# A change to a kernel

A Trainium2 kernel in raw Bass. Each change is traced through the code before it is run; then its result is given, and at the end why.

## The inputs

The reference program's inputs, by name, type and shape:

~~~text
x: float32 [6250, 256]
src: int32 [200000]
dst: int32 [200000]
edge_attr_128: float32 [200000, 128]
L0_gnn_W_edge: float32 [128, 256]
L0_gnn_b_edge: float32 [256]
L0_gnn_W1: float32 [256, 256]
L0_gnn_b1: float32 [256]
L0_gnn_W2: float32 [256, 256]
L0_gnn_b2: float32 [256]
L0_gnn_eps: float32 []
L0_gnn_gamma: float32 [256]
L0_gnn_beta: float32 [256]
L1_gnn_W: float32 [4, 256, 64]
L1_gnn_att: float32 [4, 128]
~~~

## The kernel

This version passes the check below. Parts that the changes do not touch are left out, as marked.

~~~python
from contextlib import ExitStack
import concourse.bass as bass
from concourse import mybir
ALU = mybir.AluOpType
ACT = mybir.ActivationFunctionType
AX = mybir.AxisListType
F32 = mybir.dt.float32
BF16 = mybir.dt.bfloat16
I32 = mybir.dt.int32
P = 128
NODES = 6250
EDGES = 200000
D = 256
HALF = D // P
EDGE_D = 128
HEADS = 4
HEAD_D = D // HEADS
J = 8
GROUP = P * J
GROUPS = -(-EDGES // GROUP)
EPAD = GROUPS * GROUP
RING = 4
ROUNDS = GROUPS // RING
PAIRS = J // 2
WIN = 128
ROW = D + HEADS
CHUNK = 448
CHUNKS = -(-NODES // CHUNK)
NPAD = CHUNK * CHUNKS
TAIL = NODES - CHUNK * (CHUNKS - 1)
TILES = 4
SUB = CHUNK // TILES
STEPS = CHUNKS // 2
ACC_W = NPAD + WIN
LINE = EPAD // P
# ... lines 36 to 41 left out
FLOOR = -80.0
ES_LIMIT = 19.0
NEG_NEAR = -40.0
# ... lines 45 to 50 stand in the diff
            return ctx.enter_context(nc.sbuf_tensor(name, shape, dt))
        def sem(name):
            return ctx.enter_context(nc.semaphore(name))
        def dram(name, shape, dt=F32):
            return nc.dram_tensor(name, shape, dt).ap()
        z_tab = dram("z_tab", (NPAD, ROW))
        es_tab = dram("es_tab", (NPAD, HEADS))
        ed_tab = dram("ed_tab", (NPAD, HEADS))
        ed_parts = dram("ed_parts", (NPAD + WIN, PARTS * HEADS), BF16)
        score_tab = dram("score_tab", (GROUPS, P, J * HEADS))
# ... lines 61 to 67 stand in the diff
        onehot = sb("onehot", [P, 3, J, WIN])
        idx = sb("idx", [P, RING, J], I32)
        dst_off = sb("dst_off", [P, GROUPS, J])
# ... lines 71 to 74 left out
        hot_t = sb("hot_t", [P, GROUP], BF16)
        ed_win = sb("ed_win", [P, RING, PARTS * HEADS], BF16)
        score = sb("score", [P, 3, J * HEADS])
# ... lines 78 to 84 left out
        part = sb("part", [P, 1])
        ones_row = sb("ones_row", [1, P])
        plan = sb("plan", [1, 3, GROUPS], I32)
        agg_sb = sb("agg_sb", [WIN, ROW])
        expo = sb("expo", [P, RING, J * HEADS])
        iota_i = sb("iota_i", [P, WIN], I32)
        iota = sb("iota", [P, WIN])
# ... lines 92 to 98 stand in the diff
        ln_eps = sb("ln_eps", [P, 1])
        bn_eps = sb("bn_eps", [P, 1])
        stats = sb("stats", [P, HALF, CHUNKS, 6])
# ... lines 102 to 107 left out
        counts = sb("counts", [P, 1])
# ... lines 109 to 122 left out
        early = node_x[:, :, :].rearrange("p k n -> p (k n)")
        dst_raw = early[:, 12 * D:12 * D + GROUPS * J].bitcast(I32)
        firsts = early[:, 20 * D:20 * D + 2 * GROUPS].bitcast(I32).rearrange("p (a n) -> p a n", a=2)
# ... lines 126 to 131 stand in the diff
        ones_bf = onehot[:, 2, 2, 0:P // 2].bitcast(BF16)
        plan_f = early[0:1, 24 * D:24 * D + 3 * GROUPS].rearrange("p (a n) -> p a n", a=3)
        spare = rows[:, :, :, :].rearrange("p r j c -> p (r j c)")
        def halves(ap):
            return ap.rearrange("p (k n) -> p k n", k=HALF)
        def carve(room):
            used = [0]
            def take(*shape):
                size = 1
# ... lines 141 to 181 left out
        psum = ctx.enter_context(nc.psum_tensor("psum", [P, 8, 512], F32))
        banks = [psum[:, n, :] for n in range(8)]
        agg_ps, turn_ps = banks[4], banks[5]
        iota_turn = [banks[n][:, 512 - WIN:512] for n in (6, 7)]
        iota_ps, expo_ps = banks[1][:, 0:WIN], banks[1][:, WIN:WIN + J * HEADS]
# ... lines 187 to 191 left out
        passed = sem("passed")
# ... lines 193 to 195 left out
        class Layer:
            def __init__(self, n):
                s = lambda name: sem(f"{name}{n}")
                self.idx_in = [s(f"idx_in_{u}_") for u in range(RING)]
                self.rows_in = [s(f"rows_in_{u}_") for u in range(RING)]
                self.edge_in = [s(f"edge_in_{u}_") for u in range(RING)]
                self.edge_done, self.summed, self.msg_ready = s("edge_done"), s("summed"), s("msg_ready")
                self.onehot_ready, self.agg_ready, self.agg_copied = s("onehot"), s("agg"), s("aggc")
                self.turned, self.group_done = s("turned"), s("group_done")
                self.x_onehot, self.x_agg, self.x_copied = s("x_onehot"), s("x_agg"), s("x_copied")
                self.x_turned, self.x_added = s("x_turned"), s("x_added")
                self.acc_zero = s("acc_zero")
# ... lines 208 to 213 stand in the diff
        def two(name):
            return [sem(f"{name}{b}_") for b in range(2)]
# ... lines 216 to 218 left out
        l_in = [sem(f"l_in{n}_") for n in range(4)]
        l_zout, l_eout = (two(f"l_{x}") for x in ("zout", "eout"))
# ... lines 221 to 232 left out
        m_last, m_lastT, m_carry, m_carryT = (sem(f"m_{x}") for x in ("last", "lastT", "carry", "carryT"))
# ... lines 234 to 238 left out
        def rounds(eng, body, finish_nodes=None, ends=0, begun=False, peeled=0):
# ... lines 240 to 243 left out
            def end(n):
                return eng.value_load(node_ends[0:1, ends, bass.ds(n, 1)], min_val=0, max_val=ROUNDS - 1)
# ... lines 246 to 255 left out
            with eng.If(chunks > 0):
                with eng.Fori(0, chunks) as c:
                    lo, hi = end(c), end(c + 1)
# ... lines 259 to 261 left out
            lo = end(chunks)
# ... lines 263 to 265 left out
        def last_nodes(eng, finish_nodes, c0):
            with eng.If(c0 < CHUNKS - 1):
                with eng.Fori(c0, CHUNKS - 1) as c:
                    finish_nodes(c, GROUPS)
# ... lines 270 to 275 stand in the diff
            again = int(layer == 1 and not fast)
            def load_ends(i, u, g):
                of_padding = isinstance(g, int) and g == GROUPS
                base = 0 if of_padding else sp.value_load(plan[0:1, 0, bass.ds(g, 1)], min_val=0, max_val=NODES)
                if not (first_round(i) and g < 2):
                    sp.wait_ge(L.spread_hot, g - 1)
                    sp.sem_inc(passed, 1)
                sp.dma_start(dst_t[:, u % 2, :], t["dst_jp"][g].to_broadcast([P, GROUP])).then_inc(L.dst_in[u % 2], 16)
                if not first_round(i):
                    sp.wait_ge(L.edge_done, g - RING + 1)
                sp.sem_inc(passed, 1)
                sp.dma_start(ed_win[:, u, :], ed_parts[bass.ds(base, WIN), :]).then_inc(L.ed_in[u], 16)
            def load_nodes(c, done):
                sp.wait_ge(a_pe1, HALF * c)
                sp.sem_inc(passed, 1)
                sp.dma_start(x_in[0], t["x_t"][:, :, bass.ds(c * CHUNK, CHUNK)]).then_inc(a_in, 16)
# ... lines 292 to 298 stand in the diff
                if layer == 0:
                    sp.wait_ge(L.edge_done, PAIRS * (g - RING + 1))
# ... lines 301 to 317 stand in the diff
        def pass_gathers(pool, L, layer, begun=False):
            table, width = (t["x"], D) if layer == 0 else (z_tab, ROW)
            again = int(layer == 1 and not begun)
            def body(i, u, g):
                if not first_round(i):
                    pool.wait_ge(L.group_done, g - RING + 1)
                    pool.sem_inc(passed, 1)
# ... lines 325 to 331 stand in the diff
            for k in range(HALF):
                last = pe.transpose(turn_ps[:, k * WIN:(k + 1) * WIN], agg_sb[:, k * P:(k + 1) * P],
# ... lines 334 to 337 left out
            last.then_inc(dst_sem, 1)
# ... lines 339 to 361 left out
        def mlp_act(act, bank1, bank2):
            def finish_nodes(c, done):
# ... lines 364 to 369 left out
                for k in range(HALF):
                    ins = act.activation(node_x[:, k, bass.ds(c * CHUNK, CHUNK)], banks[bank2 + k][:, 0:CHUNK],
                                         ACT.Identity, bias=cols[:, 1, k:k + 1])
                ins.then_inc(a_act2, 1)
# ... lines 374 to 417 left out
        def finish_nodes_act(act, group_done):
            def finish_nodes(c, done):
                at = bass.ds(c * CHUNK, CHUNK)
# ... lines 421 to 429 left out
                for s in range(TILES):
                    ins = act.activation(out_c[0:SUB, s, :], out_c[0:SUB, s, :], ACT.Identity,
# ... lines 432 to 443 left out
        def finish_nodes_dve(dve):
            def finish_nodes(c, done):
                at = c if isinstance(c, int) else bass.ds(c, 1)
# ... lines 447 to 485 left out
        def pass_matmuls(pe, L, layer, fast=False):
            finish_nodes = finish_nodes_pe(pe) if layer == 1 else mlp_pe(pe, L.group_done)
            width = D if layer == 0 else ROW
            msgs = PAIRS if layer == 0 else 2
            def edge_products(i, u, g, pairs):
                for q in pairs:
# ... lines 492 to 499 left out
                    last.then_inc(L.edge_done, 1)
            def spread_ed(i, u, g):
                pe.wait_ge(L.spread_hot, g + 1)
                pe.wait_ge(L.ed_in[u % RING], 16 * (i + u // RING) + 16)
                for j in range(J):
# ... lines 505 to 519 stand in the diff
                    pe.wait_ge(L.group_done, g)
                turn(pe, L, L.turned)
            def extras(u, g):
# ... lines 523 to 530 left out
            def body(i, u, g):
                n = g if first_round(i) else RING
                if layer == 0:
                    edge_products(i, u, g, range(PAIRS - 1))
# ... lines 535 to 541 stand in the diff
                    turn_first(g - 1, n == 1)
                if fast and layer == 1:
                    spread_ed(i, u + 1, g + 1)
            if fast and layer == 1:
                spread_ed(0, 0, 0)
# ... lines 547 to 553 stand in the diff
            last_nodes(pe, finish_nodes, c0 if fast else 0)
        def pass_act(act, L, layer, fast=False):
            width = D if layer == 0 else ROW
            def copy_window(dst_sem):
                act.copy(agg_sb[:, 0:width], agg_ps[0:WIN, 0:width]).then_inc(dst_sem, 1)
            def copy_first(g, at_start):
                act.wait_ge(L.agg_ready, g + 1)
# ... lines 561 to 570 left out
            def body(i, u, g):
                start = first_round(i) and g == 0
                if layer == 0:
                    for q in range(PAIRS):
# ... lines 575 to 578 left out
                        act.activation(pair, pair, ACT.Relu).then_inc(L.msg_ready, 1)
                else:
                    if fast:
                        act.wait_ge(L.scored, g + 1)
# ... lines 583 to 599 stand in the diff
            last_nodes(act, finish_nodes, c0 if fast else 0)
        def pass_vector(dve, L, layer, fast=False):
            window_base = dve.alloc_register(f"window_base{layer}{fast}")
            def score_edges(i, u, g):
                js = lambda ap: ap.rearrange("p (j h) -> p j h", j=J)
                parts = banks[0][:, 0:J * PARTS * HEADS].rearrange("p (j q h) -> p j h q", j=J, q=PARTS)
# ... lines 606 to 613 stand in the diff
                dve.drain()
                dve.tensor_scalar(score[:, 2, :], lrelu[:, 0, :], 0.0, NEG_NEAR, ALU.is_equal, ALU.mult)
                dve.tensor_tensor(score[:, 0, :], lrelu[:, 0, :], lrelu[:, 1, :], ALU.subtract)
                dve.drain()
                dve.tensor_tensor(expo[:, u, :], score[:, 0, :], score[:, 2, :], ALU.add).then_inc(L.scored, 1)
            def add_window(base):
                at = bass.ds(base, WIN)
# ... lines 621 to 626 left out
            def make_hot_t(i, u, g):
                dve.wait_ge(L.dst_in[u % 2], 32 * i + 16 * (u // 2) + 16)
                if not (isinstance(g, int) and g == 0):
                    dve.wait_ge(L.edge_done, g)
                for q in range(4):
                    part = slice(q * GROUP // 4, (q + 1) * GROUP // 4)
# ... lines 633 to 659 left out
            def make_onehot(hot, off, dst_sem):
                dve.tensor_tensor(onehot[:, hot, :, :], off.unsqueeze(2).to_broadcast([P, J, WIN]),
                                  iota[:, :].unsqueeze(1).to_broadcast([P, J, WIN]), ALU.is_equal).then_inc(dst_sem, 1)
# ... lines 663 to 666 left out
            def body(i, u, g):
# ... lines 668 to 671 left out
                if layer == 0:
                    dve.wait_ge(L.rows_in[u], 16 * J * (i + 1))
# ... lines 674 to 676 left out
                    def add_edges(q):
                        dve.wait_ge(L.edge_done, PAIRS * g + q + 1)
                        pair = rows[:, u, 2 * q:2 * q + 2, 0:D]
                        dve.tensor_tensor(pair, pair, banks[q][:, :].rearrange("p (j d) -> p j d", j=2),
                                          ALU.add).then_inc(L.summed, 1)
# ... lines 682 to 690 left out
                    add_edges(3)
                else:
                    if fast:
# ... lines 694 to 707 stand in the diff
                    finish((u - 1) % RING, g - 1)
            if fast and layer == 1:
                make_hot_t(0, 0, 0)
# ... lines 711 to 714 left out
        def single0_loads(sp):
            def load_nodes(c, at):
                sp.wait_ge(a_sum, c)
                sp.sem_inc(passed, 1)
                sp.dma_start(x_in[0], t["x_t"][:, :, bass.ds(c * CHUNK, CHUNK)]).then_inc(a_in, 16)
# ... lines 720 to 738 stand in the diff
                if b == 0:
                    pe.wait_ge(layer0.edge_in[u], 16 * i + 16)
                if not (first_round(i) and g == 0):
                    pe.wait_ge(added, 2 * g + b - 1)
                for q in range(2):
                    bank = banks[2 * b + q]
                    pe.matmul(bank[:, 0:2 * D], ones_bf[:, :], bias_rhs[:, :], start=True, stop=False)
                    for h in range(2):
                        j = 4 * b + 2 * q + h
# ... lines 748 to 761 stand in the diff
                pe.wait_ge(layer0.agg_copied, g + 1)
                if not early:
                    pe.wait_ge(layer0.group_done, g - 1)
# ... lines 765 to 768 left out
            def body(i, u, g):
                n = g if first_round(i) else GROUPS
# ... lines 771 to 780 stand in the diff
                for m in range(HALF):
                    for k in range(HALF):
                        last = pe.matmul(banks[2 + m][:, 0:CHUNK], w1[:, k, m * P:(m + 1) * P],
# ... lines 784 to 792 left out
            def finish_nodes(c, at):
                pe.wait_ge(added, 2 * at + 1)
                with pe.If(c > 0):
                    second_product(c - 1)
                pe.wait_ge(added, 2 * at + 2)
# ... lines 798 to 807 left out
            pe.wait_ge(added, 2 * GROUPS - 1)
            with pe.If(c0 > 0):
# ... lines 810 to 835 stand in the diff
                    act.activation(x_in[1][:, k, :], banks[2 + k][:, 0:CHUNK], ACT.Relu,
                                   bias=cols[:, 0, k:k + 1]).then_inc(a_act1, 1)
            before = act.alloc_register("chunk_before")
            def second_bias(c):
                act.wait_ge(a_pe2, c + 1)
                for k in range(HALF):
                    ins = act.activation(node_x[:, k, bass.ds(c * CHUNK, CHUNK)], banks[k][:, 0:CHUNK],
                                         ACT.Identity, bias=cols[:, 1, k:k + 1])
                ins.then_inc(a_act2, 1)
# ... lines 845 to 853 left out
            act.sem_inc(a_act2, 1)
            c0 = rounds(act, body, finish_nodes)
# ... lines 856 to 861 stand in the diff
        def single0_vector(dve):
            def step():
# ... lines 864 to 872 stand in the diff
                dve.tensor_tensor(onehot[:, u % 2, 0:n, :], here.unsqueeze(2).to_broadcast([P, n, WIN]),
                                  iota_turn[(u + 1) % 2].unsqueeze(1).to_broadcast([P, n, WIN]),
                                  ALU.is_equal).then_inc(layer0.onehot_ready, 1)
            def add_window(u, g, halves):
                base = dve.value_load(plan[0:1, 0, bass.ds(g, 1)], min_val=0, max_val=NODES)
                at = bass.ds(base, WIN)
                dve.wait_ge(half_done, halves)
                dve.tensor_tensor(acc[:, :, at], acc[:, :, at],
# ... lines 881 to 887 stand in the diff
                    add_window((u - 3) % RING, g - 3, 2 * g + 1)
                add_edges(i, u, g, 1)
            prev = dve.alloc_register("prev_chunk_single")
            def add_nodes(c):
                chunk = acc[:, :, bass.ds(c * CHUNK, CHUNK)]
                dve.wait_ge(a_in, 16 * c + 16)
                dve.scalar_tensor_tensor(chunk, x_in[0], eps1[:, 0:1], chunk, ALU.mult, ALU.add).then_inc(a_sum, 1)
# ... lines 895 to 898 left out
            def earlier_statistics(c, back):
                with dve.If(c > back - 1):
                    dve.wait_ge(a_act2, c + 2 - back)
                    dve.sem_inc(passed, 1)
# ... lines 903 to 924 left out
        def _(sp):
            for u in range(RING):
                sp.dma_start(idx[:, u, :], t["src_idx"][u]).then_inc(layer0.idx_in[u], 16)
            for out, of in ((wz[:, :, 0:D], t["wz"]), (att[:, 0, :], t["att_src"].to_broadcast([P, D])),
                            (att[:, 1, :], t["att_dst"].to_broadcast([P, D]))):
                sp.dma_start(out, of).then_inc(wz_in, 16)
            for out, of in ((b_edge[:, :], t["b_edge"].to_broadcast([P, D])), (w_edge[:, :], t["w_edge"]),
                            (eps1[:, :], t["eps"].to_broadcast([P, 1]))):
                sp.dma_start(out, of).then_inc(edge_w_in, 16)
            for out, of in ((firsts[:, 0, :], t["first"].to_broadcast([P, GROUPS])),
                            (firsts[:, 1, :], t["last"].to_broadcast([P, GROUPS])),
                            (dst_raw[:, :], t["dst_pm"])):
                sp.dma_start(out, of).then_inc(dst_in, 16)
            for u in range(RING):
                sp.dma_start(edge_in[:, u, :], t["edge_t"][u]).then_inc(layer0.edge_in[u], 16)
            for out, of in ((cols[:, 0, :], t["b1"]), (cols[:, 1, :], t["b2"]),
                            (cols[:, 2, :], t["gamma"]), (cols[:, 3, :], t["beta"]),
                            (w1[:, :, :], t["w1"]), (w2[:, :, :], t["w2"])):
                sp.dma_start(out, of).then_inc(const_in, 16)
            sp.wait_ge(ends_ready, 1)
# ... lines 945 to 950 stand in the diff
            sp.dma_start(ed_parts[NPAD:NPAD + WIN, :], zero_b[:, :]).then_inc(l_tail, 16)
            sp.wait_ge(a_pe1, HALF * CHUNKS)
            def load_x(c):
                if c >= 4:
                    sp.wait_ge(l_res, c - 3)
                sp.sem_inc(passed, 1)
                sp.dma_start(buf_x[c % 4], t["x_t"][:, :, nodes(c)]).then_inc(l_in[c % 4], 16)
            def table_rows(tab, c):
                return tab[nodes(c), :].rearrange("(s p) c -> p s c", s=TILES)
# ... lines 960 to 966 stand in the diff
                    load_x(c + 4)
                sp.wait_ge(l_zc, TILES * (c + 1))
                sp.sem_inc(passed, 1)
                sp.dma_start(table_rows(z_tab, c), z_sb[c % 2][0:SUB, :, 0:ROW]).then_inc(l_zout[c % 2], 16)
                sp.wait_ge(l_split, c + 1)
                sp.sem_inc(passed, 1)
# ... lines 973 to 975 left out
            for b in range(2):
                sp.wait_ge(l_zout[b], 16 * STEPS)
                sp.wait_ge(l_eout[b], 16 * STEPS)
# ... lines 979 to 981 left out
            with sp.If(bounded < 1):
                for u in range(RING):
                    sp.wait_ge(layer1.rows_in[u], 16 * J)
                for tab, lo in ((es_tab, 0), (ed_tab, HEADS)):
                    sp.dma_start(tab.rearrange("(s p) c -> p s c", p=SUB),
                                 score_all[0:SUB, :, lo:lo + HEADS]).then_inc(tabs_out, 16)
                sp.wait_ge(tabs_out, 32)
                with sp.Fori(0, GROUPS // 2) as i:
# ... lines 990 to 994 left out
                    for u in range(2):
                        g = i * 2 + u
                        sp.wait_ge(s_score, g + 1)
                        sp.dma_start(score_tab[g], expo[:, u, :]).then_inc(s_stored[u], 16)
                for u in range(2):
                    sp.wait_ge(s_stored[u], 16 * (GROUPS // 2))
                line = score_tab.rearrange("g p c -> (g p c)").rearrange("(q n) -> q n", q=P)
                sp.dma_start(acc_line(0), line).then_inc(m_in, 16)
# ... lines 1003 to 1012 left out
        def _(pool):
            nc.gpsimd.iota(iota_i[:, :], pattern=[[1, WIN]], base=0, channel_multiplier=0).then_inc(consts, 1)
# ... lines 1015 to 1020 left out
            for u in range(RING):
                pool.wait_ge(layer0.idx_in[u], 16)
# ... lines 1023 to 1032 left out
            for c in range(CHUNKS):
                at = slice(c * TILES, (c + 1) * TILES)
# ... lines 1035 to 1074 left out
        def _(pe):
# ... lines 1076 to 1091 left out
            def turn_nodes(c):
# ... lines 1093 to 1095 left out
                for s in range(TILES):
                    at = slice(c * CHUNK + s * SUB, c * CHUNK + (s + 1) * SUB)
# ... lines 1098 to 1101 left out
            def project(c):
                for s in range(TILES):
                    at = slice(c * CHUNK + s * SUB, c * CHUNK + (s + 1) * SUB)
# ... lines 1105 to 1135 left out
        def _(act):
# ... lines 1137 to 1147 left out
            def batch_norm(c):
                if c >= 2:
                    act.wait_ge(l_res, c - 1)
                for k in range(HALF):
                    ins = act.activation(buf_r[c % 2][:, k, :], node_x[:, k, nodes(c)], ACT.Relu,
# ... lines 1153 to 1185 left out
        def _(dve):
# ... lines 1187 to 1346 left out
            with dve.If(bounded < 1):
# ... lines 1348 to 1372 left out
                for n in range(2):
                    pen, data, way = ((pen_in, e, slice(None)), (pen_out, f, slice(None, None, -1)))[n]
                    end = (LINE - 1, 0)[n]
# ... lines 1376 to 1409 left out
            with dve.Else():
                dve.wait_ge(layer1.acc_zero, 1)
                for b in range(2):
                    dve.wait_ge(l_zout[b], 16 * STEPS)
                    dve.wait_ge(l_eout[b], 16 * STEPS)
# ... lines 1415 to 1418 left out
def kernel(x, src, dst, edge_attr_128, L0_gnn_W_edge, L0_gnn_b_edge, L0_gnn_W1, L0_gnn_b1, L0_gnn_W2, L0_gnn_b2,
# ... lines 1420 to 1425 left out
    src_p = np.concatenate([np.asarray(src), np.zeros(pad, np.int32)])
    dst_p = np.concatenate([np.asarray(dst), np.full(pad, NODES, np.int32)])
    edge_p = np.concatenate([edge, np.zeros((pad, EDGE_D), edge.dtype)])
    x_t = np.zeros((D, NPAD), x.dtype)
    x_t[:, :NODES] = x.T
    by_half = lambda w: np.ascontiguousarray(np.asarray(w).reshape(HALF, P, -1).transpose(1, 0, 2))
# ... lines 1432 to 1440 stand in the diff
        "dst_jp": np.concatenate([dst_p, np.full(GROUP, NODES, np.int32)]).reshape(GROUPS + 1, P, J)
                    .transpose(0, 2, 1).reshape(GROUPS + 1, 1, GROUP),
        "first": dst_p[::GROUP].reshape(1, GROUPS),
# ... lines 1444 to 1465 left out
~~~

## The check

Each version is built for the chip and then run in the instruction-level simulator with its race detector on. The run must end, and the outputs must be finite and agree with the reference within bounds. A version can fail by a data race, a semaphore race, a deadlock, NaN or inf, wrong values, a read of memory that it has not written, or a refusal by the build. The simulator fills memory that was never written with NaN and refuses most reads of bytes that still belong to an earlier tile. The race detector takes semaphore waits and drains, with what follows from them, as order. Queue order serves between TensorE's matmuls and transposes, except in the row-tile case below; on another engine it does not order a compute instruction's write after an earlier compute instruction's read, whatever the distance. It also counts as data races, when nothing orders them, two engines on one PSUM bank and 32-partition quadrant, reads included; two matmuls from different row tiles of one tiling mode into one bank and quadrant; and two Pool instructions in which different Q7 cores both read or both write the same 16 partitions, the cores being counted from each operand's start partition. A wait on an engine's compute instruction covers its earlier compute instructions. Most reads of SBUF or PSUM bytes last written under another tensor's name are refused, padding included.

## Change 1, to the kernel above

~~~diff
--- before.py
+++ after.py
@@ -45,6 +45,11 @@
 PARTS = 3
 LAG = 3
 WEIGHT_LOADS = 6
+FAR_AT = RING * J - 1
+FAR_LO = (0, 44, 88, P)
+FAR_MID = ((24, 68, 112), (20, 68, 108))
+FAR_OF = [[[(FAR_LO[q], mid[q]) for q in range(3)], [(mid[q], FAR_LO[q + 1]) for q in range(3)]] for mid in FAR_MID]
+FAR_N = [[sum(hi - lo for lo, hi in part) for part in of] for of in FAR_OF]
 def build(nc, t):
     with ExitStack() as ctx:
         def sb(name, shape, dt=F32):
@@ -61,7 +66,9 @@
         expo_tab = dram("expo_tab", (GROUPS, P, J * HEADS))
         acc = sb("acc", [P, HALF, ACC_W])
         node_x = sb("node_x", [P, HALF, NPAD])
-        rows = sb("rows", [P, RING, J, ROW])
+        tiles = sb("tiles", [P, RING * J + 1, ROW])
+        rows = tiles[:, 0:RING * J, :].rearrange("p (r j) c -> p r j c", r=RING)
+        far_at = [sb(f"far_at{n}", [1, max(of[n] for of in FAR_N)], I32) for n in range(2)]
         edge_room = sb("edge_room", [P, ACC_W])
         edge_in = edge_room[:, 0:RING * GROUP].rearrange("p (r n) -> p r n", r=RING)
         den = edge_room[0:HEADS, :]
@@ -92,7 +99,6 @@
         ident = sb("ident", [P, P])
         mean_w = sb("mean_w", [P, P])
         b_edge = sb("b_edge", [P, D])
-        w1x = sb("w1x", [P, HALF, D])
         weights = sb("weights", [P, 5 * CHUNK])
         cols = sb("cols", [P, 4, HALF])
         eps1 = sb("eps1", [P, 1])
@@ -126,6 +132,7 @@
         is_before = early[:, 32 * D:32 * D + GROUPS]
         wz_tmp = early[:, 40 * D:44 * D].rearrange("p (m n) -> p m n", n=D)
         att = hot_t[:, :].bitcast(F32).rearrange("p (a n) -> p a n", a=2)
+        w1x = hot_t[:, :].bitcast(F32).rearrange("p (k n) -> p k n", k=HALF)
         bias_rest = early[:, 36 * D:38 * D].rearrange("p (a n) -> p a n", a=2)
         bias_part = early[:, 38 * D:39 * D].bitcast(BF16).rearrange("p (a n) -> p a n", a=2)
         bias_rhs = onehot[:, 2, 0:2, :].rearrange("p j n -> p (j n)").bitcast(BF16)
@@ -208,6 +215,8 @@
                 self.spread_hot, self.scored = s("spread_hot"), s("scored")
                 self.ed_in = [s(f"ed_in_{u}_") for u in range(RING)] if n else []
                 self.dst_in = [s(f"dst_in_{u}_") for u in range(2)] if n else []
+                self.far_in = [s(f"far_in_{q}_") for q in range(3)]
+                self.far_at_in = [s(f"far_at_in_{e}_") for e in range(2)]
         layer0, layer1 = Layer(0), Layer(1)
         half_done, added, bias_ready = sem("half_done"), sem("added"), sem("bias_ready")
         a_sum = sem("a_sum")
@@ -270,6 +279,58 @@
             finish_nodes(CHUNKS - 1, GROUPS)
         def filled(g):
             return -(-(EDGES - (GROUPS - 1) * GROUP) // J) if isinstance(g, int) and g == GROUPS - 1 else P
+        def gathered(u, i):
+            return 16 * (J - 1) * i + 16 if u == RING - 1 else 16 * J * i
+        def far_tile(m):
+            if isinstance(m, int):
+                return tiles[:, FAR_AT + m % 2, :]
+            return tiles[:, bass.ds(FAR_AT + m % 2, 1), :].rearrange("p a c -> p (a c)")
+        def far_wait(eng, L, m):
+            for q in range(3):
+                eng.wait_ge(L.far_in[q], 16 * (FAR_LO[q + 1] - FAR_LO[q]) * m + 16)
+        class FarRows:
+            def __init__(self, eng, L, layer):
+                self.eng, self.L, self.layer, self.e = eng, L, layer, int(eng is not nc.sync)
+                self.at = [eng.alloc_register(f"far_row{layer}_{n}") for n in range(24)]
+                self.stage(1)
+            def stage(self, m):
+                line = t["far_idx"][self.layer, m:m + 1, :] if isinstance(m, int) else (
+                    t["far_idx"][self.layer, bass.ds(m, 1), :])
+                n = FAR_N[self.layer]
+                lo = n[0] * self.e
+                self.eng.dma_start(far_at[self.e][:, 0:n[self.e]], line[:, lo:lo + n[self.e]]).then_inc(
+                    self.L.far_at_in[self.e], 16)
+            def begin(self, m, q):
+                eng, L = self.eng, self.L
+                size = 16 * (FAR_LO[q + 1] - FAR_LO[q])
+                if q == 0:
+                    if self.layer == 0:
+                        eng.wait_ge(half_done, 8 * m - 5)
+                    else:
+                        eng.wait_ge(L.edge_done, 4 * m - 2)
+                    eng.sem_inc(passed, 1)
+                    eng.wait_ge(L.far_at_in[self.e], 16 * m)
+                    eng.sem_inc(passed, 1)
+                eng.wait_ge(L.far_in[q], size * m - size + 16)
+                eng.sem_inc(passed, 1)
+                counts = [hi - lo for lo, hi in FAR_OF[self.layer][self.e]]
+                first = sum(counts[:q])
+                eng.load(self.at[0:counts[q]], far_at[self.e][0:1, first:first + counts[q]])
+                if q == 2:
+                    self.stage(m + 1)
+            def some(self, m, q, piece=0, of=1):
+                eng, (lo, hi) = self.eng, FAR_OF[self.layer][self.e][q]
+                table, width = (t["x"], D) if self.layer == 0 else (z_tab, ROW)
+                out = far_tile(m)
+                for n in range((hi - lo) * piece // of, (hi - lo) * (piece + 1) // of):
+                    row = eng.snap(self.at[n], min_val=0, max_val=NODES - 1)
+                    eng.dma_start(out[lo + n:lo + n + 1, 0:width], table[bass.ds(row, 1), 0:width]).then_inc(
+                        self.L.far_in[q], 16)
+            def end(self):
+                self.eng.wait_ge(self.L.far_at_in[self.e], 16 * ROUNDS)
+            def third(self, m, q):
+                self.begin(m, q)
+                self.some(m, q)
         def first_round(i):
             return isinstance(i, int) and i == 0
         def pass_loads(sp, L, layer, fast=False):
@@ -292,7 +353,9 @@
             def body(i, u, g):
                 if layer == 0 and first_round(i):
                     return
-                if not first_round(i):
+                if fast and not first_round(i):
+                    sp.wait_ge(L.rows_in[u], gathered(u, i))
+                elif not first_round(i):
                     sp.wait_ge(L.rows_in[u], 16 * J * (i + again))
                 if not (fast and first_round(i)):
                     sp.dma_start(idx[:, u, :], t["src_idx"][g]).then_inc(L.idx_in[u], 16)
@@ -301,17 +364,24 @@
                     sp.dma_start(edge_in[:, u, :], t["edge_t"][g]).then_inc(L.edge_in[u], 16)
                 elif fast:
                     load_ends(i, u, g)
+                    if u > 0 and not first_round(i):
+                        far.third(i, u - 1)
                 else:
                     if not first_round(i):
                         sp.wait_ge(L.group_done, g - RING + 1)
                     sp.dma_start(expo[:, u, :], expo_tab[g]).then_inc(L.edge_in[u], 16)
+            if fast:
+                far = FarRows(sp, L, 1)
+                for q in range(3):
+                    sp.sem_inc(L.far_in[q], 16)
             rounds(sp, body)
             if layer == 0:
                 last_nodes(sp, load_nodes, 0)
             if fast and layer == 1:
                 load_ends(ROUNDS, 0, GROUPS)
-        def gather(L, table, width, u, count=P):
-            for j in range(J):
+                far.end()
+        def gather(L, table, width, u, count=P, far=False):
+            for j in range(J - 1 if far and u == RING - 1 else J):
                 nc.gpsimd.indirect_dma_start(
                     rows[0:count, u, j, 0:width], None, table,
                     bass.IndirectOffsetOnAxis(ap=idx[0:count, u, j:j + 1], axis=0)).then_inc(L.rows_in[u], 16)
@@ -325,7 +395,7 @@
                 pool.wait_ge(L.idx_in[u], 16 * (i + again) + 16)
                 if not first_round(i):
                     pool.sem_inc(passed, 1)
-                gather(L, table, width, u, filled(g))
+                gather(L, table, width, u, filled(g), far=layer == 1 and begun)
             rounds(pool, body, begun=begun, peeled=1)
         def turn(pe, L, dst_sem):
             pe.sem_inc(passed, 1)
@@ -505,15 +575,16 @@
                     last = pe.matmul(banks[0][:, j * PARTS * HEADS:(j + 1) * PARTS * HEADS],
                                      hot_t[:, j * P:(j + 1) * P], ed_win[:, u % RING, :], start=True, stop=True)
                 last.then_inc(L.edge_done, 1)
-            def sum_window(hot, u, dst_sem):
+            def sum_window(hot, u, dst_sem, i=0):
                 for j in range(J):
-                    last = pe.matmul(agg_ps[0:WIN, 0:width], onehot[:, hot, j, :], rows[:, u, j, 0:width],
+                    row = far_tile(i)[:, 0:width] if u == RING - 1 and j == J - 1 and fast else rows[:, u, j, 0:width]
+                    last = pe.matmul(agg_ps[0:WIN, 0:width], onehot[:, hot, j, :], row,
                                      start=(j == 0), stop=(j == J - 1))
                 last.then_inc(dst_sem, 1)
-            def sum_first(u, g):
+            def sum_first(i, u, g):
                 pe.wait_ge(L.onehot_ready, g + 1)
                 pe.wait_ge(L.msg_ready, msgs * (g + 1))
-                sum_window(u % 2, u, L.agg_ready)
+                sum_window(u % 2, u, L.agg_ready, i)
             def turn_first(g, at_start):
                 pe.wait_ge(L.agg_copied, g + 1)
                 if not at_start:
@@ -535,7 +606,7 @@
                 if n >= 2 and not fast:
                     extras((u - 2) % RING, g - 2)
                 if n >= 1:
-                    sum_first((u - 1) % RING, g - 1)
+                    sum_first(i if u >= 1 else i - 1, (u - 1) % RING, g - 1)
                 if layer == 0:
                     edge_products(i, u, g, range(PAIRS - 1, PAIRS))
                 if n >= 1:
@@ -547,7 +618,7 @@
             c0 = rounds(pe, body, finish_nodes if fast else None, ends=1)
             if not fast:
                 extras(RING - 2, GROUPS - 2)
-            sum_first(RING - 1, GROUPS - 1)
+            sum_first(ROUNDS - 1, RING - 1, GROUPS - 1)
             turn_first(GROUPS - 1, False)
             if not fast:
                 extras(RING - 1, GROUPS - 1)
@@ -583,17 +654,38 @@
                     else:
                         act.wait_ge(L.edge_in[u], 16 * i + 16)
                         act.wait_ge(L.rows_in[u], 16 * J * (i + 2))
-                    ins = act.activation(rows[:, u, :, D:ROW], expo[:, u, :].rearrange("p (j h) -> p j h", j=J),
-                                         ACT.Exp)
+                    apart = fast and u == RING - 1 and not first_round(i)
+                    e = expo[:, u, :].rearrange("p (j h) -> p j h", j=J)
+                    ins = act.activation(rows[:, u, 0:J - apart, D:ROW], e[:, 0:J - apart, :], ACT.Exp)
+                    if apart:
+                        act.activation(far_tile(i)[:, D:ROW], e[:, J - 1, :], ACT.Exp)
                     if fast:
                         ins = act.activation(expo_ps, expo[:, u, :], ACT.Exp)
                     ins.then_inc(L.summed, 1)
+                    q, m = (u + 1) % RING, i + 1 if u == RING - 1 else i
+                    own = fast and q < 3 and not (first_round(i) and u < RING - 1)
+                    if own and u < RING - 1:
+                        far.begin(m, q)
+                        far.some(m, q, 0, 2)
                     if not start:
                         copy_first(g - 1, first_round(i) and g == 1)
+                    if own and u < RING - 1:
+                        far.some(m, q, 1, 2)
+                    elif own and first_round(i):
+                        far.third(m, q)
+                    elif own:
+                        with act.If(i < ROUNDS - 1):
+                            far.third(m, q)
                 if not start and not fast:
                     extras(g - 1)
+            if fast:
+                far = FarRows(act, L, 1)
+                for b in range(2):
+                    act.wait_ge(l_zout[b], 16 * STEPS)
             finish_nodes = finish_nodes_act(act, L.group_done) if layer == 1 else mlp_act(act, 6, 6)
             c0 = rounds(act, body, finish_nodes if fast else None, ends=1)
+            if fast:
+                far.end()
             copy_first(GROUPS - 1, False)
             if not fast:
                 extras(GROUPS - 1)
@@ -606,8 +698,15 @@
                 dve.wait_ge(L.edge_done, g + 1)
                 dve.tensor_reduce(js(score[:, 2, :]), parts, AX.X, ALU.add)
                 dve.drain()
-                dve.wait_ge(L.rows_in[u], 16 * J * (i + 1))
-                dve.tensor_tensor(js(score[:, 0, :]), js(score[:, 2, :]), rows[:, u, :, D:ROW], ALU.add)
+                dve.wait_ge(L.rows_in[u], gathered(u, i + 1))
+                apart = u == RING - 1 and not first_round(i)
+                near = slice(0, J - apart)
+                dve.tensor_tensor(js(score[:, 0, :])[:, near, :], js(score[:, 2, :])[:, near, :],
+                                  rows[:, u, near, D:ROW], ALU.add)
+                if apart:
+                    far_wait(dve, L, i)
+                    dve.tensor_tensor(js(score[:, 0, :])[:, J - 1, :], js(score[:, 2, :])[:, J - 1, :],
+                                      far_tile(i)[:, D:ROW], ALU.add)
                 dve.tensor_scalar(score[:, 1, :], score[:, 2, :], es_top[:, 0:1], None, ALU.add)
                 dve.drain()
                 dve.scalar_tensor_tensor(lrelu[:, :, :], score[:, 0:2, :], SLOPE, score[:, 0:2, :], ALU.mult, ALU.max)
@@ -694,14 +793,19 @@
                         score_edges(i, u, g)
                     dve.wait_ge(L.summed, g + 1)
                     for q in range(2):
-                        js = slice(q * J // 2, (q + 1) * J // 2)
+                        apart = fast and q == 1 and u == RING - 1 and not first_round(i)
+                        js = slice(q * J // 2, (q + 1) * J // 2 - apart)
                         z = rows[:, u, js, 0:D].rearrange("p j (h f) -> p j h f", h=HEADS)
                         w = rows[:, u, js, D:ROW]
                         if fast:
-                            w = expo_ps[:, q * J * HEADS // 2:(q + 1) * J * HEADS // 2].rearrange(
-                                "p (j h) -> p j h", h=HEADS)
-                        dve.tensor_tensor(z, z, w.unsqueeze(3).to_broadcast([P, J // 2, HEADS, HEAD_D]),
-                                          ALU.mult).then_inc(L.msg_ready, 1)
+                            w = expo_ps.rearrange("p (j h) -> p j h", h=HEADS)[:, js, :]
+                        ins = dve.tensor_tensor(z, z, w.unsqueeze(3).to_broadcast([P, J // 2 - apart, HEADS, HEAD_D]),
+                                                ALU.mult)
+                        if apart:
+                            z = far_tile(i)[:, 0:D].rearrange("p (h f) -> p h f", h=HEADS)
+                            w = expo_ps[:, (J - 1) * HEADS:J * HEADS]
+                            ins = dve.tensor_tensor(z, z, w.unsqueeze(2).to_broadcast([P, HEADS, HEAD_D]), ALU.mult)
+                        ins.then_inc(L.msg_ready, 1)
                 if fast and layer == 1:
                     make_hot_t(i, u + 1, g + 1)
                 if not (first_round(i) and g == 0):
@@ -720,19 +824,27 @@
             def body(i, u, g):
                 if first_round(i):
                     return
-                sp.wait_ge(layer0.rows_in[u], 16 * J * i)
+                sp.wait_ge(layer0.rows_in[u], gathered(u, i))
                 sp.dma_start(idx[:, u, :], t["src_idx"][g]).then_inc(layer0.idx_in[u], 16)
                 sp.wait_ge(half_done, 2 * (g - RING) + 2)
                 sp.dma_start(edge_in[:, u, :], t["edge_t"][g]).then_inc(layer0.edge_in[u], 16)
+                if u > 0:
+                    far.third(i, u - 1)
+            far = FarRows(sp, layer0, 0)
+            for q in range(3):
+                sp.sem_inc(layer0.far_in[q], 16)
             c0 = rounds(sp, body, load_nodes)
             last_nodes(sp, load_nodes, c0)
+            far.end()
+            for u in range(RING):
+                sp.wait_ge(layer0.rows_in[u], gathered(u, ROUNDS))
         def single0_gathers(pool):
             def body(i, u, g):
                 pool.wait_ge(half_done, 2 * (g - RING) + 5)
                 pool.sem_inc(passed, 1)
                 pool.wait_ge(layer0.idx_in[u], 16 * i + 16)
                 pool.sem_inc(passed, 1)
-                gather(layer0, t["x"], D, u, filled(g))
+                gather(layer0, t["x"], D, u, filled(g), far=True)
             rounds(pool, body, begun=True, peeled=1)
         def single0_matmuls(pe):
             def edge_products(i, u, g, b):
@@ -748,14 +860,15 @@
                         last = pe.matmul(bank[:, h * D:(h + 1) * D], edge_in[:, u, j * P:(j + 1) * P], w_edge[:, :],
                                          start=False, stop=(h == 1))
                 return last
-            def sum_half(u, g, b, early):
+            def sum_half(i, u, g, b, early):
                 if b == 0:
                     pe.wait_ge(layer0.onehot_ready, g + 1)
                     if not early:
                         pe.wait_ge(layer0.agg_copied, g - 1)
                 pe.wait_ge(layer0.msg_ready, 2 * g + b + 1)
                 for j in range(4 * b, 4 * b + 4):
-                    last = pe.matmul(banks[4 + u % 2][:, 0:D], onehot[:, u % 2, j, :], rows[:, u, j, 0:D],
+                    row = far_tile(i)[:, 0:D] if u == RING - 1 and j == J - 1 else rows[:, u, j, 0:D]
+                    last = pe.matmul(banks[4 + u % 2][:, 0:D], onehot[:, u % 2, j, :], row,
                                      start=(j == 0), stop=(j == J - 1))
                 return last
             def turn_window(u, g, early):
@@ -771,10 +884,10 @@
                 if n >= 3:
                     turn_window((u - 3) % RING, g - 3, n < 5)
                 if n >= 2:
-                    sum_half((u - 2) % RING, g - 2, 1, n < 4)
+                    sum_half(i if u >= 2 else i - 1, (u - 2) % RING, g - 2, 1, n < 4)
                 edge_products(i, u, g, 0).then_inc(half_done, 1)
                 if n >= 1:
-                    sum_half((u - 1) % RING, g - 1, 0, n < 3)
+                    sum_half(i if u >= 1 else i - 1, (u - 1) % RING, g - 1, 0, n < 3)
                 edge_products(i, u, g, 1).then_inc(half_done, 1)
             def first_product(c):
                 pe.wait_ge(a_sum, c + 1)
@@ -810,26 +923,48 @@
                 second_product(c0 - 1)
             u = lambda g: g % RING
             turn_window(u(GROUPS - 3), GROUPS - 3, False)
-            sum_half(u(GROUPS - 2), GROUPS - 2, 1, False).then_inc(half_done, 1)
-            sum_half(u(GROUPS - 1), GROUPS - 1, 0, False).then_inc(half_done, 1)
+            sum_half(ROUNDS - 1, u(GROUPS - 2), GROUPS - 2, 1, False).then_inc(half_done, 1)
+            sum_half(ROUNDS - 1, u(GROUPS - 1), GROUPS - 1, 0, False).then_inc(half_done, 1)
             turn_window(u(GROUPS - 2), GROUPS - 2, False)
-            sum_half(u(GROUPS - 1), GROUPS - 1, 1, False).then_inc(half_done, 1)
+            sum_half(ROUNDS - 1, u(GROUPS - 1), GROUPS - 1, 1, False).then_inc(half_done, 1)
             turn_window(u(GROUPS - 1), GROUPS - 1, False).then_inc(half_done, 1)
             pe.wait_ge(added, 2 * GROUPS)
             last_nodes(pe, finish_last, c0)
         def single0_act(act):
-            def relu(u, g, b):
+            def relu(i, u, g, b):
                 act.wait_ge(added, 2 * g + b + 1)
-                half = rows[:, u, 4 * b:4 * b + 4, 0:D]
-                act.activation(half, half, ACT.Relu).then_inc(layer0.msg_ready, 1)
+                apart = b == 1 and u == RING - 1 and not first_round(i)
+                half = rows[:, u, 4 * b:4 * b + 4 - apart, 0:D]
+                ins = act.activation(half, half, ACT.Relu)
+                if apart:
+                    one = far_tile(i)[:, 0:D]
+                    ins = act.activation(one, one, ACT.Relu)
+                ins.then_inc(layer0.msg_ready, 1)
             def copy_window(u, g, halves):
                 act.wait_ge(half_done, halves)
                 act.copy(agg_sb[:, 0:D], banks[4 + u % 2][:, 0:D]).then_inc(layer0.agg_copied, 1)
             def body(i, u, g):
-                relu(u, g, 0)
+                q, m = (u + 1) % RING, i + 1 if u == RING - 1 else i
+                own = q < 3 and not (first_round(i) and u < RING - 1)
+                inside = own and u < RING - 1
+                if inside:
+                    far.begin(m, q)
+                relu(i, u, g, 0)
+                if inside:
+                    far.some(m, q, 0, 3)
                 if not (first_round(i) and g < 2):
                     copy_window((u - 2) % RING, g - 2, 2 * g + 1)
-                relu(u, g, 1)
+                if inside:
+                    far.some(m, q, 1, 3)
+                relu(i, u, g, 1)
+                if inside:
+                    far.some(m, q, 2, 3)
+                elif own and first_round(i):
+                    far.third(m, q)
+                elif own:
+                    with act.If(i < ROUNDS - 1):
+                        far.third(m, q)
+            far = FarRows(act, layer0, 0)
             def first_relu(c):
                 for k in range(HALF):
                     act.wait_ge(a_pe1, 2 * c + k + 1)
@@ -856,6 +991,7 @@
             with act.If(c0 > 0):
                 act.reg_mov(before, c0 - 1)
                 second_bias(act.snap(before, min_val=0, max_val=CHUNKS - 2))
+            far.end()
             copy_window((GROUPS - 2) % RING, GROUPS - 2, 2 * GROUPS + 1)
             copy_window((GROUPS - 1) % RING, GROUPS - 1, 2 * GROUPS + 3)
             last_nodes(act, finish_last, c0)
@@ -864,9 +1000,15 @@
                 dve.drain()
             def add_edges(i, u, g, b):
                 dve.wait_ge(half_done, 2 * g + b + 1)
-                half = rows[:, u, 4 * b:4 * b + 4, 0:D]
-                dve.tensor_tensor(half, half, psum[:, 2 * b:2 * b + 2, :].rearrange("p b (j d) -> p (b j) d", j=2),
-                                  ALU.add).then_inc(added, 1)
+                apart = b == 1 and u == RING - 1 and not first_round(i)
+                half = rows[:, u, 4 * b:4 * b + 4 - apart, 0:D]
+                edges = psum[:, 2 * b:2 * b + 2, :].rearrange("p b (j d) -> p (b j) d", j=2)
+                ins = dve.tensor_tensor(half, half, edges[:, 0:4 - apart, :], ALU.add)
+                if apart:
+                    far_wait(dve, layer0, i)
+                    one = far_tile(i)[:, 0:D]
+                    ins = dve.tensor_tensor(one, one, edges[:, 3, :], ALU.add)
+                ins.then_inc(added, 1)
             def make_onehot(u, g):
                 n = J
                 here = dst_off[:, bass.ds(g, 1), 0:n].rearrange("p g j -> p (g j)")
@@ -881,7 +1023,7 @@
                                   banks[6 + u % 2][:, 0:HALF * WIN].rearrange("p (k n) -> p k n", k=HALF), ALU.add)
                 dve.drain().then_inc(layer0.group_done, 1)
             def body(i, u, g):
-                dve.wait_ge(layer0.rows_in[u], 16 * J * (i + 1))
+                dve.wait_ge(layer0.rows_in[u], gathered(u, i + 1))
                 add_edges(i, u, g, 0)
                 make_onehot(u, g)
                 if not (first_round(i) and g < 3):
@@ -945,6 +1087,8 @@
             one_window = sp.value_load(single[0:1, 0:1], min_val=0, max_val=1)
             with sp.If(one_window < 1):
                 pass_loads(sp, layer0, 0)
+                for u in range(RING):
+                    sp.wait_ge(layer0.rows_in[u], 16 * J * ROUNDS)
             with sp.Else():
                 single0_loads(sp)
             sp.wait_ge(acc_zeroed, 1)
@@ -960,7 +1104,6 @@
             for c in range(4):
                 load_x(c)
             for u in range(RING):
-                sp.wait_ge(layer0.rows_in[u], 16 * J * ROUNDS)
                 sp.dma_start(idx[:, u, :], t["src_idx"][u]).then_inc(layer1.idx_in[u], 16)
             for c in range(CHUNKS):
                 if c + 4 < CHUNKS:
@@ -1432,9 +1575,11 @@
     by_col = lambda v: np.ascontiguousarray(np.asarray(v).reshape(HALF, P).T)
     att = np.asarray(L1_gnn_att)
     end = np.full(1, -1, np.int32)
+    far_src = np.concatenate([src_p.reshape(ROUNDS, RING, P, J)[:, RING - 1, :, J - 1], np.zeros((1, P), np.int32)])
     arrays = {
         "x": x,
         "src_idx": src_p.reshape(GROUPS, P, J),
+        "far_idx": np.stack([np.concatenate([far_src[:, lo:hi] for part in of for lo, hi in part], axis=1) for of in FAR_OF]),
         "dst_idx": dst_p.reshape(GROUPS, P, J),
         "dst_pm": dst_p.reshape(GROUPS, P, J).transpose(1, 0, 2).reshape(P, GROUPS * J),
         "dst_ext": np.concatenate([end, dst_p, end]).reshape(1, EPAD + 2),
~~~

### Trace

1. The hunks in order.
 - Constants: FAR_AT = 31, FAR_LO = (0,44,88,128), and splits FAR_MID per layer.
 - `rows` becomes a view of `tiles` [P, 33, 260]. `far_at` (two [1,n] I32) is new, and `w1x` moves from its own tensor into `hot_t`.
 - New semaphores far_in[3] and far_at_in[2] per layer.
 - FarRows: SP and ACT load row indices into registers and issue one-row DMAs into tile 31 + m%2.
 - pass_loads, gather, sum_window, pass_act, score_edges and the message product handle j = 7 of slot 3 apart.
 - The single0 functions get the same treatment. The rows_in wait before the layer-1 idx loads moves into the two branches. The host adds far_idx.

2. Sizes. The old `rows` took 4·8·260·4 = 33280 bytes per partition; `tiles` takes 34320, so growth is 1040. `w1x` gives back 2·256·4 = 2048. far_at holds at most FAR_N. Layer 0: SP parts 24+24+24 = 72, ACT 20+20+16 = 56. Layer 1: SP 20+24+20 = 64, ACT 24+20+20 = 64. So far_at is [1,72] and [1,64], 288 and 256 bytes. The net is about −464 bytes plus padding, so space shrinks.

3. Host array. far_src is (ROUNDS+1, 128). GROUPS = ceil(200000/1024) = 196 and ROUNDS = 49, so far_src has 50 lines. `for part in of` takes SP then ACT: 72+56 = 128 columns for layer 0 and 64+64 for layer 1. `lo = n[0]*e` picks the right half, and `first = sum(counts[:q])` walks the thirds in the same order. The largest `stage` is m+1 with m = 48, which is 49, and line 49 exists.

4. Which m are loaded? m = 0 comes from the Pool gather in the peeled first round; the body's gather with far=True skips j = 7 for u = 3. In layer 0 the first round is outside `rounds(pool, body, begun=True, peeled=1)`: `pool.wait_ge(layer0.idx_in[u], 16)` heads an initial gather, its body unseen. rows_in[3] then reaches 128 after round 0, and adds 112 per round: 128+112i after round i. `gathered(3, i)` = 112i+16 gives 128 at i = 1, 240 at i = 2. This agrees. The tile for m = 0 is tiles[31] = rows[:,3,7], the Pool's own target.

5. Parity. Tile index 31 + m%2: m = 1 uses tile 32, m = 2 uses tile 31 again. Consumers use far_tile(i) with u = 3. For u = 0 in PE sum_first the index is `i if u >= 1 else i - 1`, which is right for group g−1. In layer 0 the half-1 sum of g−2 has slot 3 at u = 1, where `i if u >= 2 else i - 1` gives i−1. Right again. With i a python 0 and u = 0, n is small and the call is skipped. The final calls use ROUNDS−1 = 48.

6. Is the tile free when m is begun? Tile of m was used by m−2, last group 4(m−2)+3 = 4m−5. Layer 0 `half_done >= 8m−5`. half_done gains two per group: the first increment of group g is 2g+1, on edge_products(g,0), which follows sum_half(g−2, 1). For group 4m−5 that is g = 4m−3, value 2(4m−3)+1 = 8m−5. Exact. For m = 1 it is 3, harmless, as tile 32 is untouched. Layer 1 waits `edge_done >= 4m−2`. sum_first(4m−5) runs in body g = 4m−4; spread_ed of g+1 = 4m−3 follows it and increments edge_done to 4m−2. Exact again. A wait on PE covers its earlier matmuls, and DVE and ACT uses of that tile precede the matmul through msg_ready.

7. Only q = 0 has this wait; q = 1 and 2 follow on the same queue, so issue order suffices for the issuing engine. SP: `far.third(i, u-1)` at u = 1,2,3 gives q = 0,1,2 for m = i. ACT: q = (u+1)%4, so u = 3 gives q = 0 of m = i+1, and u = 0, 1 give q = 1, 2 of m = i; u = 2 gives q = 3, skipped. In the first round only u = 3 is own, q = 0 of m = 1. At i = 48, u = 3 the `If` skips m = 49. So q runs 0,1,2 for m = 1..48.

8. far_in counts. Base 16 from `sp.sem_inc(far_in[q], 16)`. size = 16·44 for q = 0,1 and 16·40 for q = 2. After m full: 16 + size·m. begin waits `size*(m-1)+16`, so m = 1 waits for 16, and later m waits for the previous third in full by both engines. far_wait asks 16 + size·m. Because both engines wait for the full m−1 count before adding, no m+1 increment can meet the wait for m until m is full; and m+1 increments passing while DVE waits m only mean m landed. Can m+1 begin before DVE's far_wait(m)? It needs half_done 8m+3, which is group 4m+1, after PE's edge product of that bank needs `added`, which follows far_wait on 4m−1's group but not on 4m+3's. So increments of m+1 may occur before DVE waits for m, but the wait threshold is already met; ge semantics hold. Whether the detector calls it a race: the value m was reached strictly before, so it can be met only by m's increments.

9. Can far_in be read by ACT q = 0, m = 1 in layer 0 before SP's sem_inc? That only waits. The mixed kind, an engine increment of 16 and DMA increments, is ordered by begin's wait on 16.

10. far_at handling. `stage(1)` at construction gives far_at_in[e] = 16; begin(m, 0) waits 16m. At q = 2, after `eng.load`, stage(m+1) issues a DMA overwriting far_at. Does the load to registers complete before the DMA on the same engine? Loads run on the sequencer that then issues the DMA; the skill does not say so. Two of these reads, q = 0 and 1, also precede it, and each is followed by `sem_inc`s only for q = 1, 2. The q = 2 load has no `passed` increment behind it before the dma_start. The issued instruction order is load then dma_start, and elsewhere `sp.value_load(plan...)` reads are never overwritten by the next DMA, so the page gives no precedent. The row DMAs in `some` consume the registers after. This stays a suspicion about a sequencer read, which finishes before the next sequencer instruction runs.

11. far_at end counts: stages 1..49 give 49·16 = 16·ROUNDS, and `end` waits that. Layer 1 stages the same far_at tensor after layer 0's end on both SP and ACT, so its writes follow. In the branch with one_window false no layer-0 far staging exists. FarRows(sp, layer1) is built in the fast pass.

12. Who issues? `int(eng is not nc.sync)`: SP passed into the block is `sp`; if that were not the nc.sync object, e would be 1 for both and far_at_in[0] would never rise. Whether the two are one object stands in unseen builder behaviour; the raw example mixes `sync.` and `nc.sync.` in one block, so identity is plausible.

13. Registers. Each FarRows takes 24 registers, on SP two (layer 0 and 1) and ACT two: 48 per engine beside other scratch. Largest counts: SP 24, ACT 24. The skill does not give a limit.

14. Deadlock? SP at (i, u=1) third(i,0) waits half_done 8i−5, after waiting `half_done >= 2(g−4)+2` = 8i−4 for g = 4i+1. Already met. third(i,1) waits far_in of m−1 full, needing ACT's m−1 q = 1, issued at ACT (i−1, u=0), before group 4i−4's relu. SP at u = 2 waits half_done 8i−2, group 4i−2 second half or so, past that. ACT begins q = 0 of m = i+1 at u = 3 after relu of 4i+3: needs half_done 8i+3, far below 8i+8. ACT's q = 1 of m = i at u = 0 needs third m−1 full, long landed.
 DVE at g = 4i+3 needs SP's q = 2 at (i, u=3), behind half_done 2(4i−1)+2 = 8i, and rows_in[3] gathered(3,i). Pool's gather for g waits half_done 8i+3 at u = 3 (2(4i−1)+5). No ring closes.
 Layer 1: SP load_ends waits edge_done g−3 and spread_hot g−1; ACT q = 1 needs nothing ahead of group 4i. edge_done 4m−2 for SP at u = 1, m = i: SP load_ends(i,1,4i+1) supplies ed_win of 4i+1. edge_done 4i−2 needs groups to 4i−3. Met. For ACT at (i,3): m = i+1 needs 4i+2, and scored for 4i+3 was waited, so met.

15. Table readiness. Layer-1 row reads take z_tab. ACT added `wait_ge(l_zout[b], 16*STEPS)`; SP waits the same before its pass. Layer 0 reads input x.

16. w1x in `hot_t`. `att` aliases hot_t too: `[:,:].bitcast(F32)` with GROUP = 1024 BF16 = 512 F32 = 2·256, the same bytes as w1x [P, 2, 256]. SP loads att from `t["att_src"]` at the start with wz_in. Does w1x's life cross att's? Both are written in left-out lines or early DMAs; if w1x is loaded into hot_t early by a left-out DMA while att is there, the bytes clash. The SP const loads name w1, w2 and not w1x, and no printed DMA fills it, so w1x is computed by an engine in left-out lines. Its name suggests w1 scaled or times x of edge weights; "w1x = sb(...)" sits by b_edge and `weights`. Its uses are unseen: a pe matmul near `w1`, possibly the split weights of the first product. The diff changes none of those lines, so whoever wrote the alias relied on att being done before. make_hot_t writes hot_t only in the fast layer 1, after project weights.

17. rows_in waits removed from before the idx loads. In the Else branch single0_loads waits `gathered(u, ROUNDS)`, 128·49 for u<3 and 112·49+16 for u = 3. In the other branch 128·49 as before. Layer-1 semaphores are separate, and the passing `again` logic is 0 in fast. Layer-1 fast: gather far only `layer == 1 and begun`; SP's body wait gathered(u,i) matches. The slow branch with `bounded < 1` waits rows_in 16·J from the first peeled gather, unchanged.

18. Partially filled last group: filled(195) = ceil((200000−199680)/8) = 40 partitions, u = 3, i = 48. The far loop writes all 128 partitions, those past the first 40 from padded index 0, so values are finite; padding dst = NODES drops them.

19. Elements of ACT exp. far_tile(i)[:, D:ROW] is overwritten by exp after DVE reads it in score_edges; `scored` orders it. The wait on `L.scored` on ACT also follows far_wait by DVE, so DMA writes are ordered before. PE, through msg_ready, reads z and the exp columns. The DVE product on one tile is the last before then_inc, and the wait covers the earlier one.

20. Operand shapes: far_tile z is [P,4,64], w [P,4] to [P,4,64]. `expo_ps` read keeps its bank. Layer 0 edges[:,3,:] is [P,256]. The `tiles` slice by bass.ds on a runtime m%2 is a register offset along the free dimension, legal. For PE `i - 1` under modulo stays an expression, non-negative for i ≥ 1.

21. Weighing. The semaphore arithmetic and the tile reuse waits land exactly. What remains is unseen: w1x against att in hot_t, register room, and the far_at reload after the last load. The riskiest new access is the row DMA into tile 31 + m%2, closed by `eng.wait_ge(half_done, 8 * m - 5)` and `edge_done >= 4m − 2`. A pass is forecast, with a race or stale bytes around hot_t as the main doubt.

Verdict before the run: it passes the check (chance of passing: 66 in 100).

### Result

The version passed the check.

## Why change 1 passed

A near version failed with a semaphore race:

~~~text
SemaphoreRace: The program ends on core 0 but no engine of the core is ordered after these semaphore increments. Wait for each on core 0 before the program ends (a plain Pool drain also waits for Pool's own DMAs):
  semaphore $141 far_at_in_0_0: SP (I-2044) (incremented it to 784)
  semaphore $142 far_at_in_1_0: Activation (I-10491) (incremented it to 784)
  semaphore $180 far_at_in_0_1: SP (I-3494) (incremented it to 784)
  semaphore $181 far_at_in_1_1: Activation (I-13329) (incremented it to 784)
~~~

From that version to this one (the hunks that bear on the fault; 6 others are left out):

~~~diff
--- before.py
+++ after.py
@@ -325,4 +327,6 @@
                     eng.dma_start(out[lo + n:lo + n + 1, 0:width], table[bass.ds(row, 1), 0:width]).then_inc(
                         self.L.far_in[q], 16)
+            def end(self):
+                self.eng.wait_ge(self.L.far_at_in[self.e], 16 * ROUNDS)
             def third(self, m, q):
                 self.begin(m, q)
@@ -376,4 +380,5 @@
             if fast and layer == 1:
                 load_ends(ROUNDS, 0, GROUPS)
+                far.end()
         def gather(L, table, width, u, count=P, far=False):
             for j in range(J - 1 if far and u == RING - 1 else J):
@@ -680,4 +685,6 @@
             finish_nodes = finish_nodes_act(act, L.group_done) if layer == 1 else mlp_act(act, 6, 6)
             c0 = rounds(act, body, finish_nodes if fast else None, ends=1)
+            if fast:
+                far.end()
             copy_first(GROUPS - 1, False)
             if not fast:
@@ -829,4 +836,5 @@
             c0 = rounds(sp, body, load_nodes)
             last_nodes(sp, load_nodes, c0)
+            far.end()
             for u in range(RING):
                 sp.wait_ge(layer0.rows_in[u], gathered(u, ROUNDS))
@@ -984,4 +992,5 @@
                 act.reg_mov(before, c0 - 1)
                 second_bias(act.snap(before, min_val=0, max_val=CHUNKS - 2))
+            far.end()
             copy_window((GROUPS - 2) % RING, GROUPS - 2, 2 * GROUPS + 1)
             copy_window((GROUPS - 1) % RING, GROUPS - 1, 2 * GROUPS + 3)
~~~

The version holds where it could most easily have broken, at the last prefetch of row indices. `stage(1)` runs when a `FarRows` is made, and `begin` at `q == 2` calls `self.stage(m + 1)` for m = 1 to 48. So each engine issues 49 index DMAs per layer, and the last one has no `begin` behind it: the last wait inside `begin` is `16 * m` = 768 at m = 48, while the semaphore ends at 784.

`end` closes this with `self.eng.wait_ge(self.L.far_at_in[self.e], 16 * ROUNDS)`, and 16·49 = 784. It is called in four places: both layers, on SP and on Activation, each after `rounds`.

The near version has no `end`. Its message names exactly four semaphores: `far_at_in_0_0` and `far_at_in_0_1` from SP, and `far_at_in_1_0` and `far_at_in_1_1` from Activation. Each was incremented to 784, with no engine ordered after the increment.

The deciding rule comes from the message: some engine of the core must be ordered after each DMA increment before the program ends, here by a wait. The layer-0 waits also order the last layer-0 write of `far_at` before layer 1's staging on the same engine. The six hunks left out are not shown, but they do not change the count: the message gives 784 for the near version too.

The trace in hindsight. Step 11 decided it: "stages 1..49 give 49·16 = 16·ROUNDS, and `end` waits that." It recounts to 784, but it does not say that the last increment would otherwise go unwaited, and step 21 weighed other places instead.

Step 14 is false at "issued at ACT (i−1, u=0), before group 4i−4's relu". Only `far.begin` precedes that relu; the first `far.some(m, q, 0, 3)` follows `relu(i, u, g, 0)`, and the rest follow the window copy and the second relu. No cycle arises from it.

Steps 10, 12, 13 and 16 rested on a guess or on left-out lines: the index load before the reload, the identity of `nc.sync`, register room, and `w1x` beside `att` in `hot_t`. The pass settles these for the build and, on the paths that this run took, for the simulator; a chip run is not run.

To carry over. When a loop prefetches one step ahead with a DMA that increments a semaphore, count the increments against the largest wait, and check that the last prefetch, which nothing consumes, is waited for before the program ends.
